# Rescheduling the GNN layer loop: weight splits moved to layer ends, Vector engine step cut into begin/complete, ScalarE table prefetch

A Trainium2 kernel in raw Bass, reviewed for correctness before it was run.

## The reference

~~~python
import numpy as np
import jax
import jax.numpy as jnp
def _softmax(x, axis=-1):
    return jax.nn.softmax(x, axis=axis)
def _gelu(x):
    return jax.nn.gelu(x, approximate=True)
def _silu(x):
    return jax.nn.silu(x)
def _sigmoid(x):
    return jax.nn.sigmoid(x)
def _layernorm(x, axis=-1, eps=1e-05):
    m = jnp.mean(x, axis=axis, keepdims=True)
    v = jnp.var(x, axis=axis, keepdims=True)
    return (x - m) / jnp.sqrt(v + eps)
def _scatter_add(tgt, idx, src, axis=0):
    return tgt.at[idx].add(src)
def _segment_sum(src, seg, n):
    return jax.ops.segment_sum(src, seg, n)
kernel_name = 'mk_adj_preln_d2_adj_r2_8a39d0'
def setup_inputs(seed: int=0):
    np.random.seed(seed)
    _w = jnp.asarray
    def _rec_inputs():
        import jax
        import jax.numpy as jnp
        _gk = jax.random.key(seed)
        x = -0.0002928 + 1 * jax.random.normal(jax.random.fold_in(_gk, 1), (32, 256, 256), jnp.float32)
        _a = jax.random.bernoulli(jax.random.fold_in(_gk, 2), 0.0625, (32, 256, 256))
        _a = jnp.logical_or(_a, jnp.swapaxes(_a, -1, -2))
        _a = jnp.logical_or(_a, jnp.eye(256, dtype=bool))
        adj = _a.astype(jnp.int32)
        return (x, adj)
    x, adj = _rec_inputs()
    def _L0_gnn_setup():
        import jax, jax.numpy as jnp
        import numpy as np
        L = 3
        D = 256
        B, N = (8, 512)
        EPS = 1e-05
        def layernorm(x, gamma, beta):
            mu = jnp.mean(x, axis=-1, keepdims=True)
            var = jnp.var(x, axis=-1, keepdims=True)
            return (x - mu) * jax.lax.rsqrt(var + EPS) * gamma + beta
        key = jax.random.key(seed)
        ks = jax.random.split(key, 12)
        s = 1.0 / np.sqrt(D)
        node_features = jax.random.normal(ks[0], (B, N, D), dtype=jnp.float32)
        adjacency_matrix = jax.random.randint(ks[1], (B, N, N), 0, 2, dtype=jnp.int32)
        return {'node_features': node_features, 'adjacency_matrix': adjacency_matrix, 'attn_w': jax.random.normal(ks[2], (L, 2 * D), dtype=jnp.float32) * (1.0 / np.sqrt(2 * D)), 'attn_b': jax.random.normal(ks[3], (L,), dtype=jnp.float32) * 0.01, 'W1': jax.random.normal(ks[4], (L, D, 4 * D), dtype=jnp.float32) * s, 'b1': jnp.zeros((L, 4 * D), dtype=jnp.float32), 'W2': jax.random.normal(ks[5], (L, 4 * D, D), dtype=jnp.float32) * (1.0 / np.sqrt(4 * D)), 'b2': jnp.zeros((L, D), dtype=jnp.float32), 'g1': jnp.ones((L, D), dtype=jnp.float32), 'beta1': jnp.zeros((L, D), dtype=jnp.float32), 'g2': jnp.ones((L, D), dtype=jnp.float32), 'beta2': jnp.zeros((L, D), dtype=jnp.float32)}
    _L0_gnn_all = _L0_gnn_setup()
    _L0_gnn_in = {k: v for k, v in _L0_gnn_all.items() if k in ('attn_w', 'attn_b', 'W1', 'b1', 'W2', 'b2', 'g1', 'beta1', 'g2', 'beta2')}
    del _L0_gnn_all
    def _L1_gnn_setup():
        import jax, jax.numpy as jnp
        import numpy as np
        ALPHA = 0.2
        K_NUM = 16
        NEG_INF = -9000000000000000.0
        key = jax.random.key(seed)
        k1, k2, k3, k4 = jax.random.split(key, 4)
        B, N, F_in, F_out = (4, 1024, 256, 256)
        h = jax.random.normal(k1, (B, N, F_in), dtype=jnp.float32)
        adj = jax.random.randint(k2, (B, N, N), 0, 2, dtype=jnp.int32)
        def xavier(k, shape, gain=1.414):
            fan_in, fan_out = (shape[0], shape[1])
            bound = gain * np.sqrt(6.0 / (fan_in + fan_out))
            return jax.random.uniform(k, shape, jnp.float32, -bound, bound)
        W = xavier(k3, (F_in, F_out))
        a = xavier(k4, (2 * F_out, 1))
        return {'h': h, 'adj': adj, 'W': W, 'a': a}
    _L1_gnn_all = _L1_gnn_setup()
    _L1_gnn_in = {k: v for k, v in _L1_gnn_all.items() if k in ('W', 'a')}
    del _L1_gnn_all
    return {'x': x, 'adj': adj, 'L0_gnn_attn_w': _L0_gnn_in['attn_w'], 'L0_gnn_attn_b': _L0_gnn_in['attn_b'], 'L0_gnn_W1': _L0_gnn_in['W1'], 'L0_gnn_b1': _L0_gnn_in['b1'], 'L0_gnn_W2': _L0_gnn_in['W2'], 'L0_gnn_b2': _L0_gnn_in['b2'], 'L0_gnn_g1': _L0_gnn_in['g1'], 'L0_gnn_beta1': _L0_gnn_in['beta1'], 'L0_gnn_g2': _L0_gnn_in['g2'], 'L0_gnn_beta2': _L0_gnn_in['beta2'], 'L1_gnn_W': _L1_gnn_in['W'], 'L1_gnn_a': _L1_gnn_in['a']}
def reference(x, adj, L0_gnn_attn_w, L0_gnn_attn_b, L0_gnn_W1, L0_gnn_b1, L0_gnn_W2, L0_gnn_b2, L0_gnn_g1, L0_gnn_beta1, L0_gnn_g2, L0_gnn_beta2, L1_gnn_W, L1_gnn_a):
    import jax
    import jax.numpy as jnp
    def _L0_gnn_ref(node_features, adjacency_matrix, attn_w, attn_b, W1, b1, W2, b2, g1, beta1, g2, beta2):
        import jax, jax.numpy as jnp
        import numpy as np
        L = 3
        D = 256
        B, N = (8, 512)
        EPS = 1e-05
        def layernorm(x, gamma, beta):
            mu = jnp.mean(x, axis=-1, keepdims=True)
            var = jnp.var(x, axis=-1, keepdims=True)
            return (x - mu) * jax.lax.rsqrt(var + EPS) * gamma + beta
        n = adjacency_matrix.shape[-1]
        mask = adjacency_matrix.astype(jnp.float32) + jnp.eye(n, dtype=jnp.float32) > 0
        x = node_features
        d = x.shape[-1]
        for l in range(attn_w.shape[0]):
            si = x @ attn_w[l, :d]
            sj = x @ attn_w[l, d:]
            scores = si[:, :, None] + sj[:, None, :] + attn_b[l]
            scores = jnp.where(scores >= 0, scores, 0.2 * scores)
            scores = jnp.where(mask, scores, -jnp.inf)
            attn = jax.nn.softmax(scores, axis=-1)
            agg = jnp.einsum('bij,bjd->bid', attn, x)
            h = layernorm(x + agg, g1[l], beta1[l])
            ff = jax.nn.gelu(h @ W1[l] + b1[l], approximate=False) @ W2[l] + b2[l]
            x = layernorm(h + ff, g2[l], beta2[l])
        return x
    def _L1_gnn_ref(h, adj, W, a):
        import jax, jax.numpy as jnp
        import numpy as np
        ALPHA = 0.2
        K_NUM = 16
        NEG_INF = -9000000000000000.0
        F_out = W.shape[1]
        Wh = jnp.einsum('bnf,fo->bno', h, W)
        a1, a2 = (a[:F_out, 0], a[F_out:, 0])
        e_src = Wh @ a1
        e_dst = Wh @ a2
        e = e_src[:, :, None] + e_dst[:, None, :]
        e = jnp.where(e > 0, e, ALPHA * e)
        e = jnp.where(adj > 0, e, NEG_INF)
        attention = jax.nn.softmax(e, axis=2)
        topk_vals = jax.lax.top_k(attention, K_NUM)[0]
        kth = topk_vals[:, :, -1:]
        attention = jnp.where(attention < kth, 0.0, attention)
        h_prime = jnp.einsum('bij,bjo->bio', attention, Wh)
        return jax.nn.elu(h_prime)
    h = jnp.maximum(_layernorm(x, axis=-1), 0.0)
    x = x + _L0_gnn_ref(h, adj, L0_gnn_attn_w, L0_gnn_attn_b, L0_gnn_W1, L0_gnn_b1, L0_gnn_W2, L0_gnn_b2, L0_gnn_g1, L0_gnn_beta1, L0_gnn_g2, L0_gnn_beta2)
    h = jnp.maximum(_layernorm(x, axis=-1), 0.0)
    x = x + _L1_gnn_ref(h, adj, L1_gnn_W, L1_gnn_a)
    return x
_drawn_inputs = setup_inputs
def setup_inputs(seed=0):
    import zlib
    import numpy as np
    out = dict(_drawn_inputs(seed))
    spreads = {'L0_gnn_b1': (0.0, 0.1),
     'L0_gnn_b2': (0.0, 0.1),
     'L0_gnn_g1': (1.0, 0.2),
     'L0_gnn_beta1': (0.0, 0.1),
     'L0_gnn_g2': (1.0, 0.2),
     'L0_gnn_beta2': (0.0, 0.1)}
    factors = {'L0_gnn_attn_b': 180.025}
    for name, (base, spread) in spreads.items():
        noise = np.random.default_rng([zlib.crc32(name.encode()), seed]).standard_normal(out[name].shape)
        drawn = base * np.exp(spread * noise) if base else spread * noise
        out[name] = jnp.asarray(drawn.astype(out[name].dtype))
    for name, factor in factors.items():
        out[name] = (out[name] * factor).astype(out[name].dtype)
    return out
~~~

## The kernel before

This version passed the check below.

Parts that the change does not touch are left out, as marked.

~~~python
import concourse.bass as bass
from concourse import mybir
from contextlib import ExitStack
def gnn_adjacency_kernel(nc, x, adj, vectors, attn_b, w1, b1, w2, w_out, a_out, neg_mask, out):
    F32 = mybir.dt.float32
    F32R = mybir.dt.float32r
    BF16 = mybir.dt.bfloat16
    I32 = mybir.dt.int32
    ALU = mybir.AluOpType
    ACT = mybir.ActivationFunctionType
    AX = mybir.AxisListType
    P = 128
    BATCH, N, D = x.shape
    LAYERS, HIDDEN = w1.shape[0], w1.shape[2]
    GRAPHS = 2
    GROUPS = BATCH // GRAPHS
    NB = N // P
    KB = D // P
    TILES = GRAPHS * NB
    FB = HIDDEN // P
    TOK = TILES * P
    UNITS = LAYERS * GROUPS
    EPS = 1e-5
    SLOPE = 0.2
    TOP = 16
    DMA = 16
    VEC = ("w_src", "w_dst", "gamma1", "beta1", "b2", "gamma2", "beta2")
    NV = len(VEC)
# ... lines 29 to 34 left out
    with ctx:
        def sb(name, shape, dt):
            return ctx.enter_context(nc.sbuf_tensor(name, shape, dt))
        def sem(name):
            return ctx.enter_context(nc.semaphore(name))
        state = sb("state", [P, GROUPS, TILES, D], F32)
        w1_hi = sb("w1_hi", [P, KB, HIDDEN], F32R)
        w1_lo = sb("w1_lo", [P, KB, HIDDEN], F32R)
        w2_hi = sb("w2_hi", [P, FB, D], F32R)
        w2_lo = sb("w2_lo", [P, FB, D], F32R)
        w_raw = sb("w_raw", [P, 2, 1024], F32)
        vec = sb("vec", [P, LAYERS, NV, D], F32)
        mask = sb("mask", [P, 2, TILES, N], BF16)
        prob = sb("prob", [P, TILES, N], F32)
# ... lines 49 to 56 left out
        g_raw = sb("g_raw", [P, 2, TOK], F32)
        gt_hi = sb("gt_hi", [P, FB, TOK], F32R)
        gt_lo = sb("gt_lo", [P, FB, TOK], F32R)
        ident = sb("ident", [P, P], F32)
        ident_r = sb("ident_r", [P, P], F32R)
        neg_diag = sb("neg_diag", [P, P], BF16)
        b1_col = sb("b1_col", [P, LAYERS * FB], F32)
        ab_col = sb("ab_col", [P, LAYERS], F32)
        src_dst = sb("src_dst", [P, 2, TILES], F32)
        src_b = sb("src_b", [P, TILES], F32)
        dst_hi = sb("dst_hi", [P, TILES], F32R)
        dst_lo = sb("dst_lo", [P, TILES], F32R)
        neg_max = sb("neg_max", [P, TILES], F32)
        row_sum = sb("row_sum", [P, TILES], F32)
        row_inv = sb("row_inv", [P, TILES], F32)
        neg_inv = sb("neg_inv", [P, TILES], F32)
        stats = sb("stats", [P, TILES, 6], F32)
        mean_var = sb("mean_var", [P, TILES, 2], F32)
        var_eps = sb("var_eps", [P, TILES], F32)
        rstd = sb("rstd", [P, TILES], F32)
        minus_half = sb("minus_half", [P, TILES], F32)
        top8 = sb("top8", [P, TILES, 8], F32)
        next8 = sb("next8", [P, TILES, 8], F32)
        mask_dram = nc.dram_tensor("mask_store", [GROUPS, P, TILES * N], BF16, kind="Internal").ap()
        z_ps = ctx.enter_context(nc.psum_tensor("z_ps", [P, 2, TOK], F32))
        y_ps = ctx.enter_context(nc.psum_tensor("y_ps", [P, TILES, D], F32))
        s_ps = ctx.enter_context(nc.psum_tensor("s_ps", [P, TILES, D], F32))
        t_ps = ctx.enter_context(nc.psum_tensor("t_ps", [P, 2, TOK], F32))
        wh_hi = [gt_hi[:, 2 * i:2 * i + 2, :].rearrange("p f (c d) -> p (f c) d", d=D)
                 for i in range(2)]
        wh_lo = [gt_lo[:, 2 * i:2 * i + 2, :].rearrange("p f (c d) -> p (f c) d", d=D)
                 for i in range(2)]
        elu = [vec[:, 1 + i, 0:TILES, :] for i in range(2)]
        wh_unused = vec[:, 0, 2:2 + TILES, :].bitcast(BF16).rearrange("p c (s n) -> p c s n", s=2)
        agg_ps = z_ps[:, :, :].rearrange("p b (c d) -> p (b c) d", d=D)
        wo_hi, wo_lo = w1_hi[:, 0, :], w1_lo[:, 0, :]
        const_loaded = sem("const_loaded")
        const_set = sem("const_set")
        ident_set = sem("ident_set")
        x_loaded = [sem(f"x_loaded{i}") for i in range(2)]
        adj_loaded = [sem(f"adj_loaded{i}") for i in range(2)]
        adj_eye = sem("adj_eye")
        mask_made = sem("mask_made")
        mask_stored = sem("mask_stored")
        in_normed = sem("in_normed")
        x_ready = sem("x_ready")
        w_loaded = [sem(f"w_loaded{i}") for i in range(2)]
        w_hi_done = sem("w_hi_done")
        w_split = sem("w_split")
        mask_loaded = sem("mask_loaded")
        node_scores = sem("node_scores")
# ... lines 108 to 138 left out
        g_split = sem("g_split")
        y_done = sem("y_done")
        res2_done = sem("res2_done")
        norm2_done = sem("norm2_done")
# ... lines 143 to 153 left out
        top8_done = sem("top8_done")
        replaced = sem("replaced")
        next8_done = sem("next8_done")
        kept_done = sem("kept_done")
        neg_part = sem("neg_part")
        pos_part = sem("pos_part")
        elu_exp = sem("elu_exp")
        elu_done = sem("elu_done")
        out_ready = sem("out_ready")
        out_stored = [sem(f"out_stored{i}") for i in range(2)]
        block = ctx.enter_context(nc.Block())
        def final_steps(eng, step):
            step(0, 0)
            with eng.Fori(0, GROUPS // 2 - 1) as i:
                step(2 * i + 1, 1)
                step(2 * i + 2, 0)
            step(GROUPS - 1, 1)
        def wait_alone(eng, semaphore, count):
            eng.wait_ge(semaphore, count)
            eng.nop(nofuse=True)
        CHUNKS = 4
        NORMS_IN = GROUPS
        def norm1_index(u):
            return NORMS_IN + (0 if isinstance(u, int) and u == 0 else 2 * u - 1)
        def norm2_index(t):
            last = isinstance(t, int) and t == UNITS - 1
            return NORMS_IN + 2 * t + (1 if last else 2)
        def norm3_index(d):
            return NORMS_IN + 2 * UNITS + d
        def weight_chunk(hi, k):
            w1_part, w2_part = (w1_hi, w2_hi) if hi else (w1_lo, w2_lo)
            if k < 2:
                return w1_part[:, k, :]
            return w2_part[:, (k - 2) * 4:(k - 1) * 4, :].rearrange("p f d -> p (f d)")
        @block.sync
        def _(sp):
            sp.dma_start(ident[:, :], neg_mask[:, 0:P]).then_inc(const_loaded, DMA)
            sp.dma_start(g_raw[:, 0, 0:P], neg_mask[:, P:2 * P]).then_inc(const_loaded, DMA)
            sp.dma_start(b1_col[:, :], b1).then_inc(const_loaded, DMA)
            sp.dma_start(ab_col[:, :], attn_b.partition_broadcast(P)).then_inc(const_loaded, DMA)
            sp.dma_start(vec[:, :, :, :].rearrange("p l v d -> p (l v d)"),
                         vectors.partition_broadcast(P)).then_inc(const_loaded, DMA)
            def load_group(g, slot):
# ... lines 197 to 207 left out
            load_group(1, 1)
            with sp.Fori(0, GROUPS // 2 - 1) as i:
                for slot in range(2):
                    g = 2 * i + slot
# ... lines 212 to 215 left out
            def load_mask(u):
                slot = u % 2
                g = u % GROUPS
                if not (isinstance(u, int) and u == 0):
                    wait_alone(sp, mask_loaded, DMA * u)
                if not (isinstance(u, int) and u < 2):
                    wait_alone(sp, scores_done, u - 1)
                sp.dma_start(mask[:, bass.ds(slot, 1), :, :].rearrange("p s c n -> p (s c n)"),
                             mask_dram[bass.ds(g, 1), :, :].rearrange("g p n -> (g p) n")
                             ).then_inc(mask_loaded, DMA)
            def load_weights(l, k):
# ... lines 227 to 229 left out
                else:
# ... lines 231 to 233 left out
                    dst = w_raw[:, k % 2, :].rearrange("p (f d) -> p f d", f=4)
                if not (isinstance(l, int) and l == 0 and k < 2):
                    wait_alone(sp, w_split, CHUNKS * l + k - 1)
                sp.dma_start(dst, src).then_inc(w_loaded[k % 2], DMA)
            def layer_loads(l, units):
                load_weights(l, 2)
                load_weights(l, 3)
                with sp.Fori(0, units) as g:
                    load_mask(l * GROUPS + g + 3)
            load_mask(0)
# ... lines 244 to 246 left out
            load_mask(2)
            with sp.Fori(0, LAYERS - 1) as l:
                layer_loads(l, GROUPS)
                load_weights(l + 1, 0)
                load_weights(l + 1, 1)
            layer_loads(LAYERS - 1, GROUPS - 3)
            wait_alone(sp, g_split, FB * UNITS)
            sp.dma_start(g_raw[:, 0, :].rearrange("p (k d) -> p k d", k=KB),
                         w_out.rearrange("(k p) d -> p k d", p=P)).then_inc(wo_loaded, DMA)
# ... lines 256 to 258 left out
            def load_again(d, slot):
                if isinstance(d, int) and d < 2:
                    wait_alone(sp, w_split, CHUNKS * LAYERS)
                    wait_alone(sp, res2_done, 2 * UNITS)
                else:
# ... lines 264 to 288 left out
        def _(pool):
# ... lines 290 to 320 left out
            def feed_scale(l, t):
# ... lines 322 to 326 left out
                nc.gpsimd.tensor_tensor(unit_state(t), unit_state(t), row(l, "beta2"), ALU.add
                                        ).then_inc(x_ready, 1)
            def step(l, t, l_next=None, l_after=None):
                if l_next is not None:
                    gather_scale(l_next, t + 1)
# ... lines 332 to 365 left out
            def final_step(k, p):
                last = isinstance(k, int) and k == GROUPS - 1
                if not last:
                    root(norm3_index(k + 1))
                    final_mask(k + 1, 1 - p, (k + 1) // 2)
                if not (isinstance(k, int) and k == 0):
                    add_result(k - 1, 1 - p)
                if not (isinstance(k, int) and k + 2 >= GROUPS):
                    add_input(k + 2, p, (k + 2) // 2)
            add_input(0, 0, 0)
# ... lines 376 to 378 left out
            final_step(0, 0)
            with pool.Fori(0, GROUPS // 2 - 2) as i:
                final_step(2 * i + 1, 1)
                final_step(2 * i + 2, 0)
# ... lines 383 to 387 left out
        def _(act):
            def unit_state(u):
                return state[:, bass.ds(u % GROUPS, 1), :, :].rearrange("p g c d -> p (g c d)")
            with act.Fori(0, GROUPS) as g:
                act.wait_ge(in_normed, g + 1)
                nc.scalar.activation(unit_state(g), unit_state(g), ACT.Relu).then_inc(x_ready, 1)
            def edge_scores(u):
                act.wait_ge(scores_done, u + 1)
                act.wait_ge(src_done, u + 1)
                if not (isinstance(u, int) and u == 0):
                    act.wait_ge(pt_done, u)
                for c in range(TILES):
                    ins = nc.scalar.activation(prob[:, c, :], s_ps[:, c, :], ACT.Identity,
                                               bias=src_b[:, c:c + 1])
                ins.then_inc(edges_done, 1)
            def exps(u):
                act.wait_ge(max_done, u + 1)
                for c in range(TILES):
                    ins = nc.scalar.activation(prob[:, c, :], prob[:, c, :], ACT.Exp,
                                               bias=neg_max[:, c:c + 1],
                                               accum_out=row_sum[:, c:c + 1])
                ins.then_inc(exp_done, 1)
            def transposed_hi(u):
                if not (isinstance(u, int) and u == 0):
                    act.wait_ge(agg_done, u)
                act.wait_ge(pt_done, u + 1)
                for b in range(GRAPHS):
                    nc.scalar.activation(pt_hi[:, b, :, :].rearrange("p j i -> p (j i)"),
                                         t_ps[:, b, :], ACT.Copy).then_inc(pt_hi_done, 1)
            def h_hi(v, func=ACT.Copy, base=0):
                if not base:
                    if not (isinstance(v, int) and v == 0):
                        act.wait_ge(z_done, FB * v)
                act.wait_ge(ht_done, v + base + 1)
                for k in range(KB):
                    nc.scalar.activation(ht_hi[:, k, :], t_ps[:, k, :], func).then_inc(ht_hi_done, 1)
            def gelu(l, t, f):
                act.wait_ge(z_done, FB * t + f + 1)
                if f >= 2:
                    act.wait_ge(g_split, FB * t + f - 1)
                nc.scalar.activation(g_raw[:, f % 2, :], z_ps[:, f % 2, :], ACT.Gelu,
                                     bias=b1_col[:, bass.ds(l * FB + f, 1)]).then_inc(g_done, 1)
                act.wait_ge(g_done, FB * t + f + 1)
                nc.scalar.activation(gt_hi[:, f, :], g_raw[:, f % 2, :], ACT.Copy
                                     ).then_inc(g_hi_done, 1)
            def split_weights(l):
                for k in range(CHUNKS):
                    act.wait_ge(w_loaded[k % 2], DMA * (2 * l + k // 2 + 1))
                    nc.scalar.activation(weight_chunk(True, k), w_raw[:, k % 2, :], ACT.Copy
                                         ).then_inc(w_hi_done, 1)
            def step(l, t, gathers=True, attends=True):
                for f in range(FB):
                    if f == 2 and gathers:
                        transposed_hi(t + 1)
                    gelu(l, t, f)
                if attends:
                    edge_scores(t + 2)
                    exps(t + 2)
                if gathers:
                    h_hi(t + 1)
            edge_scores(0)
            exps(0)
            transposed_hi(0)
            h_hi(0)
            edge_scores(1)
            exps(1)
            with act.Fori(0, LAYERS - 1) as l:
                split_weights(l)
                with act.Fori(0, GROUPS) as g:
                    step(l, l * GROUPS + g)
            last, t0 = LAYERS - 1, (LAYERS - 1) * GROUPS
            split_weights(last)
            with act.Fori(0, GROUPS - 2) as g:
                step(last, t0 + g)
            step(last, UNITS - 2, attends=False)
            step(last, UNITS - 1, gathers=False, attends=False)
            act.wait_ge(wo_loaded, 2 * DMA)
            nc.scalar.activation(wo_hi[:, 0:KB * D], g_raw[:, 0, :], ACT.Copy
                                 ).then_inc(wo_hi_done, 1)
            def project_hi(d, p):
                for b in range(2):
                    act.wait_ge(wh_done, 2 * d + b + 1)
                    nc.scalar.activation(wh_hi[p][:, 2 * b:2 * b + 2, :],
                                         y_ps[:, 2 * b:2 * b + 2, :], ACT.Copy
                                         ).then_inc(wh_hi_done, 1)
            def elu_parts(d, p):
                act.wait_ge(agg_done, UNITS + d + 1)
                act.wait_ge(neg_inv_done, d + 1)
                for c in range(TILES):
                    nc.scalar.activation(elu[p][:, c, :], agg_ps[:, c, :], ACT.Relu,
                                         scale=neg_inv[:, c:c + 1]).then_inc(neg_part, 1)
                for c in range(TILES):
                    ins = nc.scalar.activation(agg_ps[:, c, :], agg_ps[:, c, :], ACT.Relu,
                                               scale=row_inv[:, c:c + 1])
                ins.then_inc(pos_part, 1)
                act.wait_ge(neg_part, TILES * (d + 1))
                nc.scalar.activation(elu[p], elu[p], ACT.Exp, scale=-1.0).then_inc(elu_exp, 1)
            def final_step(k, p):
                more = not (isinstance(k, int) and k == GROUPS - 1)
                exps(UNITS + k)
                if more:
                    h_hi(k + 1, ACT.Relu, UNITS)
                if not (isinstance(k, int) and k == 0):
                    elu_parts(k - 1, 1 - p)
                if more:
# ... lines 493 to 498 left out
            edge_scores(UNITS)
            final_steps(act, final_step)
            act.wait_ge(out_ready, GROUPS - 2)
            elu_parts(GROUPS - 1, 1)
        @block.tensor
        def _(pe):
            def split_product(out_ap, pairs, first=True, last=True):
                for n, (l_hi, l_lo, r_hi, r_lo) in enumerate(pairs):
                    nc.tensor.matmul(out_ap, l_hi, r_hi, start=(first and n == 0), stop=False)
                    nc.tensor.matmul(out_ap, l_hi, r_lo, start=False, stop=False)
                    ins = nc.tensor.matmul(out_ap, l_lo, r_hi, start=False,
                                           stop=(last and n == len(pairs) - 1))
                return ins
            def scores(u, slot=None):
                if slot is None:
                    pe.wait_ge(mask_loaded, DMA * (u + 1))
                    slot = u % 2
                pe.wait_ge(dst_done, u + 1)
                for c in range(TILES):
                    first = c // NB * NB
                    nc.tensor.matmul(s_ps[:, c, :], neg_diag[:, :],
                                     mask[:, bass.ds(slot, 1), c, :].rearrange("p s n -> p (s n)"),
                                     start=True, stop=False)
                    for j in range(NB):
                        cols = s_ps[:, c, j * P:(j + 1) * P]
                        for part in (dst_hi, dst_lo):
                            ins = nc.tensor.matmul(
                                cols, part[:, first + j:first + j + 1].to_broadcast([P, P]),
                                ident_r[:, :], start=False,
                                stop=(part is dst_lo and j == NB - 1))
                ins.then_inc(scores_done, 1)
            def transpose_prob(u, ready):
                pe.wait_ge(ready[0], ready[1])
                for b in range(GRAPHS):
                    for j in range(NB):
                        for i in range(NB):
                            at = j * N + i * P
                            ins = nc.tensor.transpose(t_ps[:, b, at:at + P],
                                                      prob[:, b * NB + i, j * P:(j + 1) * P],
                                                      ident[:, :])
                ins.then_inc(pt_done, 1)
            def aggregate(u, to=s_ps, feat_hi=x_hi, feat_lo=x_lo):
                pe.wait_ge(pt_split, GRAPHS * (u + 1))
                pe.wait_ge(x_split, u + 1)
                for b in range(GRAPHS):
                    for i in range(NB):
# ... lines 545 to 550 left out
            def transpose_h(ready):
                pe.wait_ge(ready[0], ready[1])
                for k in range(KB):
                    for c in range(TILES):
                        ins = nc.tensor.transpose(t_ps[:, k, c * P:(c + 1) * P],
                                                  h[:, c, k * P:(k + 1) * P], ident[:, :])
                ins.then_inc(ht_done, 1)
            def expand(t, f):
                if f == 0:
                    pe.wait_ge(ht_split, KB * (t + 1))
                if f >= 2:
                    pe.wait_ge(g_done, FB * t + f - 1)
                at = slice(f * P, (f + 1) * P)
                split_product(z_ps[:, f % 2, :],
                              [(w1_hi[:, k, at], w1_lo[:, k, at], ht_hi[:, k, :], ht_lo[:, k, :])
                               for k in range(KB)]).then_inc(z_done, 1)
            def contract(t, c):
                at = slice(c * P, (c + 1) * P)
                for f in range(FB):
                    if c == 0:
                        pe.wait_ge(g_split, FB * t + f + 1)
                    pairs = [(gt_hi[:, f, at], gt_lo[:, f, at], w2_hi[:, f, :], w2_lo[:, f, :])]
                    ins = split_product(y_ps[:, c, :], pairs, f == 0, f == FB - 1)
                if c % 2:
                    ins.then_inc(y_done, 1)
            def step(t, gathers=True, attends=True):
                for f in range(FB):
                    if f == 2 and gathers:
                        transpose_prob(t + 1, (exp_done, t + 2))
                    if f == 4 and gathers:
                        aggregate(t + 1)
                    expand(t, f)
                if attends:
                    pe.wait_ge(res1_done, t + 2)
                    scores(t + 2)
                contract(t, 0)
                contract(t, 1)
                contract(t, 2)
                if gathers:
                    transpose_h((h_done, t + 2))
                contract(t, 3)
            pe.wait_ge(ident_set, 3)
            scores(0)
            transpose_prob(0, (exp_done, 1))
            aggregate(0)
            pe.wait_ge(pt_split, GRAPHS)
            transpose_h((h_done, 1))
            pe.wait_ge(res1_done, 1)
            scores(1)
            with pe.Fori(0, LAYERS - 1) as l:
                wait_alone(pe, w_split, CHUNKS * (l + 1))
                with pe.Fori(0, GROUPS) as g:
                    step(l * GROUPS + g)
            t0 = (LAYERS - 1) * GROUPS
            pe.wait_ge(w_split, CHUNKS * LAYERS)
            with pe.Fori(0, GROUPS - 2) as g:
                step(t0 + g)
            step(UNITS - 2, attends=False)
            step(UNITS - 1, gathers=False, attends=False)
            def project(d):
                pe.wait_ge(ht_split, KB * (UNITS + d + 1))
                if not (isinstance(d, int) and d == 0):
                    pe.wait_ge(dst_done, UNITS + d)
                    pe.wait_ge(x_split, UNITS + d)
                for c in range(TILES):
                    at = slice(c * P, (c + 1) * P)
                    ins = split_product(y_ps[:, c, :],
                                        [(ht_hi[:, k, at], ht_lo[:, k, at],
                                          wo_hi[:, k * D:(k + 1) * D],
                                          wo_lo[:, k * D:(k + 1) * D]) for k in range(KB)])
                    if c % 2:
                        ins.then_inc(wh_done, 1)
            def final_scores(d, p):
                pe.wait_ge(mask3_done, d + 1)
                scores(UNITS + d, p)
            def final_step(k, p):
                more = not (isinstance(k, int) and k == GROUPS - 1)
                if more:
                    pe.wait_ge(pt_split, GRAPHS * (UNITS + k))
                    transpose_h((norm3_done, k + 2))
                    project(k + 1)
                    pe.wait_ge(ht_split, KB * (UNITS + k + 2))
                transpose_prob(UNITS + k, (kept_done, k + 1))
                if more:
                    final_scores(k + 1, 1 - p)
                aggregate(UNITS + k, agg_ps, wh_hi[p], wh_lo[p])
            pe.wait_ge(wo_split, 1)
            transpose_h((norm3_done, 1))
            project(0)
            final_scores(0, 0)
            final_steps(pe, final_step)
        @block.vector
        def _(dve):
# ... lines 644 to 661 left out
            dve.wait_ge(const_loaded, 5 * DMA)
            nc.vector.tensor_copy(ident_r[:, :], ident[:, :]).then_inc(ident_set, 1)
            nc.vector.tensor_copy(neg_diag[:, :], g_raw[:, 0, 0:P]).then_inc(ident_set, 2)
            def enter(g, slot, k):
                dve.wait_ge(adj_loaded[slot], DMA * (k + 1))
                edges = h_bias[:, slot, :, :].bitcast(I32)
                for i in range(NB):
                    own = edges[:, i:TILES:NB, i * P:(i + 1) * P]
                    ins = nc.vector.tensor_tensor(own, own, ident[:, :].unsqueeze(1).to_broadcast(
                        [P, GRAPHS, P]), ALU.add)
                ins.then_inc(adj_eye, 1)
# ... lines 673 to 683 left out
                normalise(g, lambda c: tile_state(g, c), lambda c: tile_state(g, c), in_normed)
            with dve.Fori(0, GROUPS // 2) as k:
                for slot in range(2):
                    enter(2 * k + slot, slot, k)
# ... lines 688 to 694 left out
            def node_scores_end(u, ins, bias):
# ... lines 696 to 700 left out
                else:
                    nc.vector.tensor_scalar(src_b[:, :], src_dst[:, 0, :], bias, None, ALU.add
                                            ).then_inc(src_done, 1)
                dve.wait_ge(dst_hi_done, u + 1)
                nc.vector.tensor_tensor(dst_lo[:, :], src_dst[:, 1, :], dst_hi[:, :].bitcast(F32),
                                        ALU.subtract).then_inc(dst_done, 1)
            def layer_row(l, name):
                return vec[:, bass.ds(l, 1), VEC.index(name), :].rearrange("p l d -> p (l d)")
            def source_scores(l, u):
                dve.wait_ge(x_ready, u + 1)
                if not (isinstance(u, int) and u == 0):
                    dve.wait_ge(pt_done, u)
                node_products(lambda c: tile_state(u, c), 0, layer_row(l, "w_src"))
            def target_scores(l, u):
                ins = node_products(lambda c: tile_state(u, c), 1, layer_row(l, "w_dst"))
                node_scores_end(u, ins, ab_col[:, bass.ds(l, 1)])
# ... lines 717 to 720 left out
            def row_max(u):
# ... lines 722 to 724 left out
                dve.wait_ge(leaky_done, u + 1)
                nc.vector.tensor_reduce(neg_max[:, :], prob[:, :, :], AX.X, ALU.max, negate=True
                                        ).then_inc(max_done, 1)
            def transposed_low(u):
                for b in range(GRAPHS):
                    dve.wait_ge(pt_hi_done, GRAPHS * u + b + 1)
                    nc.vector.tensor_tensor(
                        pt_lo[:, b, :, :].rearrange("p j i -> p (j i)"), t_ps[:, b, :],
                        pt_hi[:, b, :, :].rearrange("p j i -> p (j i)").bitcast(F32),
                        ALU.subtract).then_inc(pt_split, 1)
            def invert(u):
                dve.wait_ge(exp_done, u + 1)
                nc.vector.reciprocal(row_inv[:, :], row_sum[:, :]).then_inc(inv_done, 1)
            def residual1(u):
                dve.wait_ge(agg_done, u + 1)
                dve.wait_ge(inv_done, u + 1)
                if not (isinstance(u, int) and u == 0):
                    dve.wait_ge(h_bias_done, u)
                    dve.wait_ge(ht_done, u)
# ... lines 744 to 747 left out
                ins.then_inc(res1_done, 1)
            def norm1_moments(u):
                wait_alone(dve, res1_done, u + 1)
                moments(norm1_index(u), lambda c: h[:, c, :])
            def norm1(u):
                normalise(norm1_index(u), lambda c: h[:, c, :], lambda c: h[:, c, :], norm1_done)
            def h_low(v):
                for k in range(KB):
                    dve.wait_ge(ht_hi_done, KB * v + k + 1)
                    nc.vector.tensor_tensor(ht_lo[:, k, :], t_ps[:, k, :],
                                            ht_hi[:, k, :].bitcast(F32), ALU.subtract
                                            ).then_inc(ht_split, 1)
            def feed_low(t, f):
                dve.wait_ge(g_hi_done, FB * t + f + 1)
                nc.vector.tensor_tensor(gt_lo[:, f, :], g_raw[:, f % 2, :],
                                        gt_hi[:, f, :].bitcast(F32), ALU.subtract
                                        ).then_inc(g_split, 1)
            def residual2(t, b):
                dve.wait_ge(y_done, 2 * t + b + 1)
                dve.wait_ge(h_bias_done, t + 1)
                rows = state[:, bass.ds(t % GROUPS, 1), 2 * b:2 * b + 2, :].rearrange(
                    "p g c d -> p (g c) d")
                hb = h_bias[:, bass.ds(t % 2, 1), 2 * b:2 * b + 2, :].rearrange(
                    "p s c d -> p (s c) d")
                nc.vector.tensor_tensor(rows, y_ps[:, 2 * b:2 * b + 2, :], hb, ALU.add
                                        ).then_inc(res2_done, 1)
            def norm2_moments(t):
                wait_alone(dve, res2_done, 2 * (t + 1))
                moments(norm2_index(t), lambda c: tile_state(t, c))
            def norm2(t):
                normalise(norm2_index(t), lambda c: tile_state(t, c), lambda c: tile_state(t, c),
                          norm2_done)
            def split_weights(l):
                for k in range(CHUNKS):
                    dve.wait_ge(w_hi_done, CHUNKS * l + k + 1)
                    nc.vector.tensor_tensor(weight_chunk(False, k), w_raw[:, k % 2, :],
                                            weight_chunk(True, k).bitcast(F32), ALU.subtract
                                            ).then_inc(w_split, 1)
            def step(t, gathers=True, l_after=None):
                for f in range(FB):
                    if gathers:
                        if f == 2:
                            transposed_low(t + 1)
                            invert(t + 1)
                        if f == 5:
                            residual1(t + 1)
                        if f == 6:
                            norm1_moments(t + 1)
                    if l_after is not None:
                        if f == 3:
                            source_scores(l_after, t + 2)
                        if f == 4:
                            target_scores(l_after, t + 2)
                    feed_low(t, f)
                if gathers:
                    norm1(t + 1)
                if l_after is not None:
                    row_max(t + 2)
                residual2(t, 0)
                if gathers:
                    h_low(t + 1)
                residual2(t, 1)
                norm2_moments(t)
                if l_after is not None:
                    x_low(t + 2)
                norm2(t)
            def attend(u):
                source_scores(0, u)
                target_scores(0, u)
                row_max(u)
                x_low(u)
            attend(0)
            transposed_low(0)
            invert(0)
            residual1(0)
            norm1_moments(0)
            norm1(0)
            h_low(0)
            attend(1)
            with dve.Fori(0, LAYERS - 1) as l:
                split_weights(l)
                with dve.Fori(0, GROUPS) as g:
                    t = l * GROUPS + g
                    step(t, l_after=(t + 2) // GROUPS)
            last, t0 = LAYERS - 1, (LAYERS - 1) * GROUPS
            split_weights(last)
            with dve.Fori(0, GROUPS - 2) as g:
                step(t0 + g, l_after=last)
            step(UNITS - 2)
            step(UNITS - 1, gathers=False)
            dve.wait_ge(wo_hi_done, 1)
            nc.vector.tensor_tensor(wo_lo[:, 0:KB * D], g_raw[:, 0, :],
                                    wo_hi[:, 0:KB * D].bitcast(F32), ALU.subtract
                                    ).then_inc(wo_split, 1)
            def norm3_moments(d):
                wait_alone(dve, x1_done, d + 1)
                moments(norm3_index(d), lambda c: tile_state(d, c))
            def norm3(d):
                dve.wait_ge(ht_done, UNITS + d)
                normalise(norm3_index(d), lambda c: tile_state(d, c), lambda c: h[:, c, :],
                          norm3_done)
            def relu_low(d):
                for k in range(KB):
                    dve.wait_ge(ht_hi_done, KB * (UNITS + d) + k + 1)
                    nc.vector.scalar_tensor_tensor(ht_lo[:, k, :], t_ps[:, k, :], 0.0,
                                                   ht_hi[:, k, :].bitcast(F32), ALU.max,
                                                   ALU.subtract).then_inc(ht_split, 1)
            def project_low(d, p):
                for b in range(2):
                    dve.wait_ge(wh_hi_done, 2 * d + b + 1)
                    ins = nc.vector.tensor_tensor(
# ... lines 859 to 890 left out
            def project_scores(d):
                dve.wait_ge(wh_done, 2 * d + 2)
                node_products(lambda c: y_ps[:, c, :], 0, vec[:, 0, 0, :], wh_unused)
                ins = node_products(lambda c: y_ps[:, c, :], 1, vec[:, 0, 1, :], wh_unused)
                node_scores_end(UNITS + d, ins, None)
            rest = g_raw[:, :, :].rearrange("p s (c n) -> p (s c) n", n=N)
            dve.wait_ge(wo_loaded, 2 * DMA)
# ... lines 898 to 902 left out
            def final_step(k, p):
                u = UNITS + k
                more = not (isinstance(k, int) and k == GROUPS - 1)
                if more:
                    norm3_moments(k + 1)
# ... lines 908 to 911 left out
                if more:
                    relu_low(k + 1)
                if not (isinstance(k, int) and k == 0):
                    join_parts(k - 1, 1 - p)
                invert(u)
                dve.wait_ge(inv_done, u + 1)
                nc.vector.tensor_scalar(neg_inv[:, :], row_inv[:, :], -1.0, None, ALU.mult
# ... lines 919 to 926 left out
def kernel(**inputs):
# ... lines 928 to 948 left out
    args = [nc.dram_tensor(k, a.shape, mb.dt.from_np(a.dtype), kind="ExternalInput").ap()
            for k, a in arrays.items()]
    out = nc.dram_tensor("out_x", get["x"].shape, mb.dt.float32, kind="ExternalOutput").ap()
# ... lines 952 to 955 left out
~~~

## The change

The change shortens the critical path of the three-layer loop. The hi/lo weight split of each layer after the first moves into the last unit of the layer before it: W1 once the last expand is done, W2 once the last contract is done, so TensorE no longer waits for `w_split` at a layer boundary. The Vector engine's step is cut into `begin` and `complete`, so the next unit's first feed-forward work covers the wait for the second layernorm's root. TensorE runs two contracts before the next scores, and ScalarE fetches the Exp and Gelu tables early with one-column activations.

~~~diff
--- before.py
+++ after.py
@@ -76,8 +76,9 @@
         rstd = sb("rstd", [P, TILES], F32)
         minus_half = sb("minus_half", [P, TILES], F32)
         top8 = sb("top8", [P, TILES, 8], F32)
         next8 = sb("next8", [P, TILES, 8], F32)
+        table_out = sb("table_out", [P, 1], F32)
         mask_dram = nc.dram_tensor("mask_store", [GROUPS, P, TILES * N], BF16, kind="Internal").ap()
         z_ps = ctx.enter_context(nc.psum_tensor("z_ps", [P, 2, TOK], F32))
         y_ps = ctx.enter_context(nc.psum_tensor("y_ps", [P, TILES, D], F32))
         s_ps = ctx.enter_context(nc.psum_tensor("s_ps", [P, TILES, D], F32))
@@ -171,8 +172,9 @@
         def wait_alone(eng, semaphore, count):
             eng.wait_ge(semaphore, count)
             eng.nop(nofuse=True)
         CHUNKS = 4
+        W1_CHUNKS, W2_CHUNKS = (0, 1), (2, 3)
         NORMS_IN = GROUPS
         def norm1_index(u):
             return NORMS_IN + (0 if isinstance(u, int) and u == 0 else 2 * u - 1)
         def norm2_index(t):
@@ -429,35 +431,45 @@
                                      bias=b1_col[:, bass.ds(l * FB + f, 1)]).then_inc(g_done, 1)
                 act.wait_ge(g_done, FB * t + f + 1)
                 nc.scalar.activation(gt_hi[:, f, :], g_raw[:, f % 2, :], ACT.Copy
                                      ).then_inc(g_hi_done, 1)
-            def split_weights(l):
-                for k in range(CHUNKS):
+            def split_weights(l, chunks):
+                for k in chunks:
                     act.wait_ge(w_loaded[k % 2], DMA * (2 * l + k // 2 + 1))
                     nc.scalar.activation(weight_chunk(True, k), w_raw[:, k % 2, :], ACT.Copy
                                          ).then_inc(w_hi_done, 1)
-            def step(l, t, gathers=True, attends=True):
+            def fetch_table(func):
+                nc.scalar.activation(table_out[:, :], ident[:, 0:1], func)
+            def step(l, t, gathers=True, attends=True, w1_next=False):
                 for f in range(FB):
                     if f == 2 and gathers:
                         transposed_hi(t + 1)
                     gelu(l, t, f)
+                if w1_next:
+                    split_weights(l + 1, W1_CHUNKS)
                 if attends:
                     edge_scores(t + 2)
-                    exps(t + 2)
+                    fetch_table(ACT.Exp)
                 if gathers:
                     h_hi(t + 1)
+                if attends:
+                    exps(t + 2)
+                    fetch_table(ACT.Gelu)
             edge_scores(0)
             exps(0)
             transposed_hi(0)
+            split_weights(0, W1_CHUNKS)
             h_hi(0)
+            split_weights(0, W2_CHUNKS)
             edge_scores(1)
             exps(1)
             with act.Fori(0, LAYERS - 1) as l:
-                split_weights(l)
-                with act.Fori(0, GROUPS) as g:
+                with act.Fori(0, GROUPS - 1) as g:
                     step(l, l * GROUPS + g)
+                step(l, l * GROUPS + GROUPS - 1, w1_next=True)
+                act.wait_ge(y_done, 2 * GROUPS * (l + 1))
+                split_weights(l + 1, W2_CHUNKS)
             last, t0 = LAYERS - 1, (LAYERS - 1) * GROUPS
-            split_weights(last)
             with act.Fori(0, GROUPS - 2) as g:
                 step(last, t0 + g)
             step(last, UNITS - 2, attends=False)
             step(last, UNITS - 1, gathers=False, attends=False)
@@ -579,13 +591,13 @@
                         transpose_prob(t + 1, (exp_done, t + 2))
                     if f == 4 and gathers:
                         aggregate(t + 1)
                     expand(t, f)
+                contract(t, 0)
+                contract(t, 1)
                 if attends:
                     pe.wait_ge(res1_done, t + 2)
                     scores(t + 2)
-                contract(t, 0)
-                contract(t, 1)
                 contract(t, 2)
                 if gathers:
                     transpose_h((h_done, t + 2))
                 contract(t, 3)
@@ -596,14 +608,13 @@
             pe.wait_ge(pt_split, GRAPHS)
             transpose_h((h_done, 1))
             pe.wait_ge(res1_done, 1)
             scores(1)
+            pe.wait_ge(w_split, CHUNKS)
             with pe.Fori(0, LAYERS - 1) as l:
-                wait_alone(pe, w_split, CHUNKS * (l + 1))
                 with pe.Fori(0, GROUPS) as g:
                     step(l * GROUPS + g)
             t0 = (LAYERS - 1) * GROUPS
-            pe.wait_ge(w_split, CHUNKS * LAYERS)
             with pe.Fori(0, GROUPS - 2) as g:
                 step(t0 + g)
             step(UNITS - 2, attends=False)
             step(UNITS - 1, gathers=False, attends=False)
@@ -776,42 +787,46 @@
                 moments(norm2_index(t), lambda c: tile_state(t, c))
             def norm2(t):
                 normalise(norm2_index(t), lambda c: tile_state(t, c), lambda c: tile_state(t, c),
                           norm2_done)
-            def split_weights(l):
-                for k in range(CHUNKS):
+            def split_weights(l, chunks):
+                for k in chunks:
                     dve.wait_ge(w_hi_done, CHUNKS * l + k + 1)
                     nc.vector.tensor_tensor(weight_chunk(False, k), w_raw[:, k % 2, :],
                                             weight_chunk(True, k).bitcast(F32), ALU.subtract
                                             ).then_inc(w_split, 1)
-            def step(t, gathers=True, l_after=None):
-                for f in range(FB):
-                    if gathers:
-                        if f == 2:
-                            transposed_low(t + 1)
-                            invert(t + 1)
-                        if f == 5:
-                            residual1(t + 1)
-                        if f == 6:
-                            norm1_moments(t + 1)
-                    if l_after is not None:
-                        if f == 3:
-                            source_scores(l_after, t + 2)
-                        if f == 4:
-                            target_scores(l_after, t + 2)
-                    feed_low(t, f)
+            def begin(t, gathers=True):
+                feed_low(t, 0)
+                feed_low(t, 1)
+                if gathers:
+                    transposed_low(t + 1)
+                    invert(t + 1)
+                feed_low(t, 2)
+            def complete(t, gathers=True, l_after=None, l_weights=None):
+                feed_low(t, 3)
+                if gathers:
+                    residual1(t + 1)
+                    norm1_moments(t + 1)
+                feed_low(t, 4)
+                feed_low(t, 5)
                 if gathers:
                     norm1(t + 1)
+                feed_low(t, 6)
+                feed_low(t, 7)
+                if l_after is not None:
+                    source_scores(l_after, t + 2)
+                    target_scores(l_after, t + 2)
+                if l_weights is not None:
+                    split_weights(l_weights, W1_CHUNKS)
+                residual2(t, 0)
                 if l_after is not None:
                     row_max(t + 2)
-                residual2(t, 0)
                 if gathers:
                     h_low(t + 1)
                 residual2(t, 1)
-                norm2_moments(t)
                 if l_after is not None:
                     x_low(t + 2)
-                norm2(t)
+                norm2_moments(t)
             def attend(u):
                 source_scores(0, u)
                 target_scores(0, u)
                 row_max(u)
@@ -820,22 +835,35 @@
             transposed_low(0)
             invert(0)
             residual1(0)
             norm1_moments(0)
+            split_weights(0, W1_CHUNKS)
             norm1(0)
             h_low(0)
+            split_weights(0, W2_CHUNKS)
             attend(1)
+            begin(0)
             with dve.Fori(0, LAYERS - 1) as l:
-                split_weights(l)
-                with dve.Fori(0, GROUPS) as g:
+                with dve.Fori(0, GROUPS - 1) as g:
                     t = l * GROUPS + g
-                    step(t, l_after=(t + 2) // GROUPS)
+                    complete(t, l_after=(t + 2) // GROUPS)
+                    begin(t + 1)
+                    norm2(t)
+                t = l * GROUPS + GROUPS - 1
+                complete(t, l_after=l + 1, l_weights=l + 1)
+                split_weights(l + 1, W2_CHUNKS)
+                begin(t + 1)
+                norm2(t)
             last, t0 = LAYERS - 1, (LAYERS - 1) * GROUPS
-            split_weights(last)
             with dve.Fori(0, GROUPS - 2) as g:
-                step(t0 + g, l_after=last)
-            step(UNITS - 2)
-            step(UNITS - 1, gathers=False)
+                complete(t0 + g, l_after=last)
+                begin(t0 + g + 1)
+                norm2(t0 + g)
+            complete(UNITS - 2)
+            begin(UNITS - 1, gathers=False)
+            norm2(UNITS - 2)
+            complete(UNITS - 1, gathers=False)
+            norm2(UNITS - 1)
             dve.wait_ge(wo_hi_done, 1)
             nc.vector.tensor_tensor(wo_lo[:, 0:KB * D], g_raw[:, 0, :],
                                     wo_hi[:, 0:KB * D].bitcast(F32), ALU.subtract
                                     ).then_inc(wo_split, 1)
~~~

## The check

The check is the build for the chip, then a run in the instruction-level simulator with its race detector on. The run must end, and the outputs must be finite and agree with the reference within bounds. The ways it can end:

A. it passes
B. a data race: two accesses to the same memory (SBUF, PSUM or DRAM) that nothing orders, a PSUM bank conflict among them
C. a semaphore race: a wait that different increments can meet, or an increment or clear that is not ordered with a wait and can change what the wait sees
D. deadlock or hang: instructions wait on each other for ever, whether the build finds the cycle, the simulator stops, or the run times out
E. NaN or inf turns up in an output or on the way
F. wrong values: finite, but they differ from the reference by more than the check allows
G. a read of memory that was never written or still holds another tile's data, or an access out of bounds
H. the build refuses the kernel: no space, an operand or instruction that the hardware rules do not allow, or a check of the builder such as low-precision accumulation
I. the chip stops the program with an error

## The review, before the run

Sizes: GROUPS 16, TILES 4, FB 8, KB 2, UNITS 48, CHUNKS 4. Each of the four PSUM tensors takes two banks.

**Weights without the TensorE wait.** `wait_alone(pe, w_split, CHUNKS * (l + 1))` is gone, so the order must come through other semaphores.
- Unit t = 16l+15, W1 write-after-read: ScalarE writes `w1_hi` after `gelu(l, t, 7)`, which waited `z_done` 8t+8, so every expand of layer l is finished. The Vector engine writes `w1_lo` after `feed_low(t, 7)` and `w_hi_done`.
- W1 read: `expand(t+1, 0)` waits `ht_split` 2(t+2). `h_low(t+1)` raises it after `split_weights(l_weights, W1_CHUNKS)` in Vector order.
- W2 write-after-read: `act.wait_ge(y_done, 2 * GROUPS * (l + 1))` is exactly 2(t+1), the last contract of the layer.
- W2 read: `contract(t+1, 0)` waits `g_split` 8(t+1)+1. That comes from `begin(t + 1)`, after `split_weights(l + 1, W2_CHUNKS)`.
- Layer 0 keeps `pe.wait_ge(w_split, CHUNKS)`.

**Weight loads.** SP issues chunks 0 and 1 of layer l+1 after `load_mask(16l+18)`, which needs `scores_done` 16l+17. That count comes from TensorE's step 16l+14, one step before ScalarE needs the data. Chunks 2 and 3 need `w_split` 4(l+1)+1 and +2, raised by the W1 split. Scores 16l+17 and 16l+18 use masks loaded before those waits. There is no cycle, and each `w_loaded` slot has one load in flight.

**Deadlock within a step.**
- Scores(t+2) need `res1_done` t+2 and `dst_done` t+3. Both come from `complete(t)` before it waits for `y_done` 2t+1, and contract 1 now precedes scores.
- ScalarE runs edge_scores, h_hi, exps. Vector runs row_max, then h_low. exps needs only row_max, and h_low needs only h_hi.
- The next step's `transpose_prob(t+2)` needs those exps, which precede gelu(t+1, 0).
- Startup and the last two units also close: `begin(47, gathers=False)` and `complete(47, gathers=False)` cover all eight feeds.

**Pool order is hidden.** `x_low(t + 2)` now precedes `norm2_moments(t)`. That hangs if Pool waits for the norm2 moments before making x_hi(t+2). The old Vector order (moments, x_low, norm2) rules out x_hi after a `feed_scale` that waits `norm2_done`. `feed_scale`'s omitted lines probably hold the root as well, which puts x_hi first. The norm indices still run norm1(t+1), norm2(t), norm1(t+2).

**Reuse of buffers.**
- `stats`, `mean_var`, `rstd`: `begin` touches none of them between `norm2_moments` and `norm2`.
- `row_sum`: exps(t+2) waits for row_max(t+2), which follows invert(t+1).
- `neg_max`: row_max(t+2) follows invert(t+1), which waited for exps(t+1).
- `y_ps`: contract(t+1, 0) waits for a feed_low issued after both residual2 calls.
- `s_ps`: scores wait `res1_done`; aggregate waits `pt_split`, downstream of edge_scores.
- `t_ps`: the next transpose_prob follows `ht_split`. Readers and writers running together use different banks.
- `prob`: edge_scores waits `src_done` and `pt_done`.

**table_out.** The Exp and Gelu fetches write the same column from ScalarE with no semaphore between them, and nothing reads it. The Trainium skill (TensorE: Matmul & The Clock Gate) gives ScalarE a strict FIFO queue, so program order should serve. A detector strict about same-engine write-after-write could object, and `wh_unused` keeps its two discarded outputs in separate halves. `ident` reaches ScalarE through `const_loaded`, `ident_set` and `scores_done`.

**Space and numerics.** By the shown shapes and an estimate of the omitted ones, SBUF holds about 212,000 of about 212,800 bytes per partition. Four more bytes fit, even padded to 32. The arithmetic is unchanged; the prefetch sees only 0 and 1.

Least trusted: the unsynchronised pair of writes to `table_out`, then the hidden Pool order behind `x_low`.

A 0.73, B 0.11, C 0.02, D 0.07, E 0.01, F 0.02, G 0.01, H 0.02, I 0.01

Forecast: A

## The result

The version failed with a data race.

~~~text
RaceCondition: Single-core race (core 0)
WRITE(table_out) without proper synchronization with prior op WRITE(table_out) which is Activation instruction #63, but this WRITE is only synchronized with Activation instructions through #62.
Prior Instruction I-1027 : ACT Activation out=[dt.float32@table_out_set:[[1, 128], [1, 1]]] in=[dt.float32@ident_set:[[128, 128], [1, 1]], 0, 1, 0] func=ActivationFunctionType.Exp 
Current Instruction I-1039 : ACT Activation out=[dt.float32@table_out_set:[[1, 128], [1, 1]]] in=[dt.float32@ident_set:[[128, 128], [1, 1]], 0, 1, 0] func=ActivationFunctionType.Gelu 
~~~

## The repair

A later version passed the same check. Against the failing version:

~~~diff
--- before.py
+++ after.py
@@ -71,19 +71,19 @@
         row_inv = sb("row_inv", [P, TILES], F32)
         neg_inv = sb("neg_inv", [P, TILES], F32)
         stats = sb("stats", [P, TILES, 6], F32)
         mean_var = sb("mean_var", [P, TILES, 2], F32)
         var_eps = sb("var_eps", [P, TILES], F32)
         rstd = sb("rstd", [P, TILES], F32)
         minus_half = sb("minus_half", [P, TILES], F32)
         top8 = sb("top8", [P, TILES, 8], F32)
         next8 = sb("next8", [P, TILES, 8], F32)
-        table_out = sb("table_out", [P, 1], F32)
+        table_out = sb("table_out", [P, 2], F32)
         mask_dram = nc.dram_tensor("mask_store", [GROUPS, P, TILES * N], BF16, kind="Internal").ap()
         z_ps = ctx.enter_context(nc.psum_tensor("z_ps", [P, 2, TOK], F32))
         y_ps = ctx.enter_context(nc.psum_tensor("y_ps", [P, TILES, D], F32))
         s_ps = ctx.enter_context(nc.psum_tensor("s_ps", [P, TILES, D], F32))
         t_ps = ctx.enter_context(nc.psum_tensor("t_ps", [P, 2, TOK], F32))
         wh_hi = [gt_hi[:, 2 * i:2 * i + 2, :].rearrange("p f (c d) -> p (f c) d", d=D)
                  for i in range(2)]
         wh_lo = [gt_lo[:, 2 * i:2 * i + 2, :].rearrange("p f (c d) -> p (f c) d", d=D)
                  for i in range(2)]
@@ -432,19 +432,20 @@
                 act.wait_ge(g_done, FB * t + f + 1)
                 nc.scalar.activation(gt_hi[:, f, :], g_raw[:, f % 2, :], ACT.Copy
                                      ).then_inc(g_hi_done, 1)
             def split_weights(l, chunks):
                 for k in chunks:
                     act.wait_ge(w_loaded[k % 2], DMA * (2 * l + k // 2 + 1))
                     nc.scalar.activation(weight_chunk(True, k), w_raw[:, k % 2, :], ACT.Copy
                                          ).then_inc(w_hi_done, 1)
             def fetch_table(func):
-                nc.scalar.activation(table_out[:, :], ident[:, 0:1], func)
+                column = 0 if func is ACT.Exp else 1
+                nc.scalar.activation(table_out[:, column:column + 1], ident[:, 0:1], func)
             def step(l, t, gathers=True, attends=True, w1_next=False):
                 for f in range(FB):
                     if f == 2 and gathers:
                         transposed_hi(t + 1)
                     gelu(l, t, f)
                 if w1_next:
                     split_weights(l + 1, W1_CHUNKS)
                 if attends:
                     edge_scores(t + 2)
~~~

## Which parts matter

Each of these was run through the same check:

- only the part of the repair at lines 80 to 80 (from `table_out = sb("table_out", [P, 1], F32)`) of the failing version: was refused by the build ("AssertionError: activation free size mismatch: AP[0] has 2 elements per partition, AP[1] has 1 elements per partition /   line 389, in gnn_adjacency_kernel: @block.scalar /   line 467, in _: step(l, l * GROUPS + g)")
- only the part of the repair at lines 441 to 441 (from `nc.scalar.activation(table_out[:, :], ident[:, 0:1], func)`) of the failing version: was refused by the build ("IndexError: slice (Some(1), Some(2), None) for dimension 1 is out of range [0, 1] for [128, 1] /   line 389, in gnn_adjacency_kernel: @block.scalar /   line 468, in _: step(l, l * GROUPS + g)")

## Why

The fault is one scratch column with two writers on one engine. `fetch_table` sends every call to the same address:

`nc.scalar.activation(table_out[:, :], ident[:, 0:1], func)`

With `table_out` declared `[P, 1]`, `fetch_table(ACT.Exp)` and `fetch_table(ACT.Gelu)` in one `step` write the same 128 elements. Neither call carries a `then_inc`, so no wait can refer to the Exp fetch directly.

The tool's numbers can be counted out, taking ScalarE activations from 1 and each loop trip separately:

- Input `ACT.Relu` loop: 16, reaching #16.
- `edge_scores(0)` 4, `exps(0)` 4, `transposed_hi(0)` 2, W1 split 2, `h_hi(0)` 2, W2 split 2: #32.
- `edge_scores(1)` 4, `exps(1)` 4: #40.
- First `step`, l = 0 and t = 0: eight `gelu` calls of two activations each and `transposed_hi(1)` of two: #58.
- `edge_scores(2)` 4: #59 to #62.
- `fetch_table(ACT.Exp)`: #63.

So the report concerns the first trip. After #63, ScalarE runs the two activations of `h_hi(1)`, then `exps(2)`, which begins with `act.wait_ge(max_done, u + 1)`. That wait follows `row_max(2)`, which waits for `leaky_done`. The last `edge_scores` activation is #62 and increments `edges_done`. The step from `edges_done` to `leaky_done` lies in omitted lines, but "through #62" is what such a chain gives.

`row_max` comes before `h_low` in Vector order, so `max_done` says nothing about the later `h_hi` activations either. No further wait stands between `exps(2)` and the Gelu fetch. When that fetch writes, the Exp write is one instruction beyond what ScalarE is known to have finished.

Pairs in different trips are covered. Each `gelu` has `act.wait_ge(g_done, FB * t + f + 1)`, by which ScalarE waits on its own completed increment, and the detector's "through" wording suggests that this covers everything earlier. That fits the repaired version, which rewrites each column every trip and passed.

The repair widens `table_out` to `[P, 2]` and gives Exp column 0 and Gelu column 1. The unordered pair then no longer shares bytes. This removes the overlap itself and does not hide it from the checker. No wait is added.

Both parts are needed together. The wider tile alone was refused because `table_out[:, :]` then has two elements against one in the input. The new indexing alone was refused because column 1 is out of range for `[128, 1]`. Those refusals came at build, so neither run says anything about the race by itself.

The rest of the rescheduling is unchanged in the passing version, so the weight splits, the `begin`/`complete` cut, the scores order and the early `x_low` passed the check. An increment on the Exp fetch with a ScalarE wait before the Gelu fetch should also order the pair; not run.

## On a chip

No harm to the result is to be expected: in the code, `table_out` is written only by `fetch_table` and read by nothing, so whichever write lands last changes no output. The ScalarE queue is strict FIFO by a skill page, but nothing shown measures whether two ScalarE writes to the same address can land out of order.

## The review in hindsight

The review found the exact place and ranked it first among those least trusted, yet gave B 0.11 and forecast A. The step that went wrong is: "The Trainium skill (TensorE: Matmul & The Clock Gate) gives ScalarE a strict FIFO queue, so program order should serve." It leaned on queue order counting as synchronisation for the race detector, and did not check this against the places where ScalarE waits on its own semaphores.

The shown code bears on that doubt. In `gelu`, ScalarE waits on its own `g_done` between two consecutive activations, and `elu_parts` waits on `neg_part` in the same way. Both guard a read after a write, so they do not settle the case of two writes, but they would be idle if the check took program order on one engine as enough for every pair. The review cited the separate halves of `wh_unused` as a counter-sign and then gave it little weight.

The review also stopped at "no semaphore between them" without asking which of its own instructions ScalarE had provably seen finish. Tracing `max_done` back through `row_max` and the omitted step behind `leaky_done` leads to `edge_scores`, issued just before the Exp fetch. That leaves the fetch uncovered, while the `g_done` waits stand between the cross-trip pairs.

Its findings on weights, deadlock and the Pool order behind `x_low` agree with the repaired version passing.

## What to carry to other kernels

When a change adds dummy instructions whose output is discarded, treat the discard tile as a real buffer: two writes to it from one engine other than TensorE still need a completion wait or an explicit drain between them, or separate bytes. For each such pair, find the last instruction of that engine whose completion is proved by a wait or an explicit drain standing before the second write, and check that the first write is not after it. A kernel that waits on its own engine's semaphores elsewhere is a sign that program order alone will not satisfy this check.
